# A change to a kernel

A Trainium2 kernel in raw Bass. Each change is traced through the code before it is run; then its result is given, and at the end why.

## The inputs

From the reference program:

~~~python
kernel_name = 'mk_prb_d1_jaxref_r8_406f87'
_drawn_inputs = setup_inputs
def setup_inputs(seed: int=0):
    np.random.seed(seed)
    _w = jnp.asarray
    def _L0_attn_setup():
        import jax, jax.numpy as jnp
        import numpy as np
        D_MODEL = 128
        H = 16
        BZ = 64
        key = jax.random.key(seed)
        ks = jax.random.split(key, 9)
        B, N = (4, 512)
        s = 1.0 / np.sqrt(D_MODEL)
        x = jax.random.normal(ks[0], (B, N, D_MODEL), jnp.float32)
        Wq = jax.random.normal(ks[1], (D_MODEL, D_MODEL), jnp.float32) * s
        Wk = jax.random.normal(ks[2], (D_MODEL, D_MODEL), jnp.float32) * s
        Wv = jax.random.normal(ks[3], (D_MODEL, D_MODEL), jnp.float32) * s
        Wo = jax.random.normal(ks[4], (D_MODEL, D_MODEL), jnp.float32) * s
        bq = jax.random.normal(ks[5], (D_MODEL,), jnp.float32) * 0.01
        bk = jax.random.normal(ks[6], (D_MODEL,), jnp.float32) * 0.01
        bv = jax.random.normal(ks[7], (D_MODEL,), jnp.float32) * 0.01
        bo = jax.random.normal(ks[8], (D_MODEL,), jnp.float32) * 0.01
        return {'x': x, 'Wq': Wq, 'bq': bq, 'Wk': Wk, 'bk': bk, 'Wv': Wv, 'bv': bv, 'Wo': Wo, 'bo': bo}
    _L0_attn_in = _L0_attn_setup()
    def _L0_ffn_setup():
        import jax, jax.numpy as jnp
        import numpy as np
        BS, L, D = (4, 256, 128)
        H, E, K = (8, 16, 2)
        HD = D // H
        I = 512 // H
        key = jax.random.key(seed)
        ks = jax.random.split(key, 10)
        s = lambda k, shp, fan: jax.random.normal(k, shp, jnp.float32) / np.sqrt(fan)
        return {'x': jax.random.normal(ks[0], (BS, L, D), jnp.float32), 'Wm': s(ks[1], (D, D), D), 'bm': jnp.zeros((D,), jnp.float32), 'expert_emb': jax.random.normal(ks[2], (HD, E), jnp.float32), 'W1': s(ks[3], (E, HD, I), HD), 'b1': jnp.zeros((E, I), jnp.float32), 'W2': s(ks[4], (E, I, HD), I), 'b2': jnp.zeros((E, HD), jnp.float32), 'Wo': s(ks[5], (D, D), D), 'bo': jnp.zeros((D,), jnp.float32)}
    _L0_ffn_in = _L0_ffn_setup()
    _d = {'L0_attn_x': _L0_attn_in['x'], 'L0_attn_Wq': _L0_attn_in['Wq'], 'L0_attn_bq': _L0_attn_in['bq'], 'L0_attn_Wk': _L0_attn_in['Wk'], 'L0_attn_bk': _L0_attn_in['bk'], 'L0_attn_Wv': _L0_attn_in['Wv'], 'L0_attn_bv': _L0_attn_in['bv'], 'L0_attn_Wo': _L0_attn_in['Wo'], 'L0_attn_bo': _L0_attn_in['bo'], 'L0_ffn_Wm': _L0_ffn_in['Wm'], 'L0_ffn_bm': _L0_ffn_in['bm'], 'L0_ffn_expert_emb': _L0_ffn_in['expert_emb'], 'L0_ffn_W1': _L0_ffn_in['W1'], 'L0_ffn_b1': _L0_ffn_in['b1'], 'L0_ffn_W2': _L0_ffn_in['W2'], 'L0_ffn_b2': _L0_ffn_in['b2'], 'L0_ffn_Wo': _L0_ffn_in['Wo'], 'L0_ffn_bo': _L0_ffn_in['bo']}
    _x0 = _d['L0_attn_x']
    _d['L0_attn_x'] = jax.random.normal(jax.random.fold_in(jax.random.key(seed), 1), (16, 512, 128), dtype=_x0.dtype)
    del _x0
    return _d
def setup_inputs(seed=0):
    import zlib
    import numpy as np
    out = dict(_drawn_inputs(seed))
    spreads = {'L0_ffn_bm': (0.0, 0.1),
     'L0_ffn_b1': (0.0, 0.1),
     'L0_ffn_b2': (0.0, 0.1),
     'L0_ffn_bo': (0.0, 0.1)}
    factors = {'L0_attn_bq': 38.231, 'L0_attn_bk': 64.0, 'L0_attn_bv': 5.843, 'L0_attn_bo': 6.164}
    for name, (base, spread) in spreads.items():
        noise = np.random.default_rng([zlib.crc32(name.encode()), seed]).standard_normal(out[name].shape)
        drawn = base * np.exp(spread * noise) if base else spread * noise
        out[name] = jnp.asarray(drawn.astype(out[name].dtype))
    for name, factor in factors.items():
        out[name] = (out[name] * factor).astype(out[name].dtype)
    return out
~~~

## The kernel

This version passes the check below. Parts that the changes do not touch are left out, as marked.

~~~python
from contextlib import ExitStack
import concourse.bass as bass
from concourse import mybir
F32 = mybir.dt.float32
BF16 = mybir.dt.bfloat16
U32 = mybir.dt.uint32
ALU = mybir.AluOpType
ACT = mybir.ActivationFunctionType
AX = mybir.AxisListType
B, N, D = 16, 512, 128
P = 128
NT = N // P
AH, AD = 16, 8
NG = AH // 2
BZ = 64
NBK = N // BZ
FH, FD = 8, 16
NE, HID = 16, 64
NTILE = NE * HID // P
# ... lines 20 to 26 stand in the diff
FFN_ROWS = len(TERMS) * FD
GATE_ROWS = 3 * NE
BIG = 3.0e38
HEAD_ORDER = [0, 2, 4, 6, 1, 3, 5, 7]
GROUPS = FH * NTILE // 2
# ... lines 32 to 34 left out
PAIR_WIDTH = sum(UNIT_WIDTH)
# ... lines 36 to 40 left out
def key_range(i):
    if i == 0:
        return 0, N
# ... lines 44 to 55 stand in the diff
class Count:
    def __init__(self):
        self.base, self.n = 0, 0
    def up(self, k=1):
        self.n += k
        return self.base + self.n
    @property
    def now(self):
        return self.base + self.n
# ... lines 65 to 79 stand in the diff
def program(nc, x, wq, bq, wk, bk, wv, bv, wo_a, wm, bm, emb, w1b1, w2, b2, wo_f, bo_a, bo_f,
            ident_d, gate_spread_d, head_sum_d, den_spread_d, rank_d, minus_d, out):
    with ExitStack() as ctx:
# ... lines 83 to 86 left out
        def sem(name):
            return ctx.enter_context(nc.semaphore(name))
        wq_sb, wk_sb, wv_sb, wm_sb, wof_sb = (sb(n, [P, D]) for n in ("wq", "wk", "wv", "wm", "wof"))
# ... lines 90 to 125 left out
        q_parts, k_parts, t_parts, g_parts = (sb(n, [P, 3, N], BF16) for n in
                                              ("q_parts", "k_parts", "t_parts", "g_parts"))
# ... lines 128 to 133 left out
        q_st = sb("q_st", [P, NG, N], BF16)
        k_st = sb("k_st", [P, 2, NG, N], BF16)
        k_dg = sb("k_dg", [P, NG, 2 * N], BF16)
        v_dg = sb("v_dg", [P, NBK, NG, 32])
# ... lines 138 to 148 left out
        u_bank, g_bank, s_bank, c_bank = (ps(n, [P, N]) for n in ("u_bank", "g_bank", "s_bank", "c_bank"))
        const_in = sem("const_in")
        made = sem("made")
        w1_split = sem("w1_split")
        w1_in = sem("w1_in")
        x_in, xr_in = sem("x_in"), sem("xr_in")
# ... lines 155 to 161 stand in the diff
        ring_full, ring_free = sem("ring_full"), sem("ring_free")
        u_full, u_free = sem("u_full"), sem("u_free")
        g_full, g_free = sem("g_full"), sem("g_free")
        s_full, s_free = sem("s_full"), sem("s_free")
        c_full, c_free = sem("c_full"), sem("c_free")
        hid_ready, gated_ready, prob_ready = sem("hid_ready"), sem("gated_ready"), sem("prob_ready")
        comb_ready, o_ready, on_ready = sem("comb_ready"), sem("o_ready"), sem("on_ready")
        k_turn, kd_in, halves_added = sem("k_turn"), sem("kd_in"), sem("halves_added")
        xb_ready, y_out = sem("xb_ready"), sem("y_out")
        dve_done, act_done, pool_done = sem("dve_done"), sem("act_done"), sem("pool_done")
        x_rows = x.rearrange("(b t p) d -> b p t d", p=P, t=NT)
        out_rows = out.rearrange("(b t p) d -> b p t d", p=P, t=NT)
        loads = [
            (wm_sb[:, :], wm), (ident[:, :], ident_d), (wq_sb[:, :], wq), (wk_sb[:, :], wk),
# ... lines 176 to 186 left out
        def _(sp):
            x_used, xr_used, c_seen, ring_seen = Count(), Count(), Count(), Count()
            q_s, k_s, t_s, g_s, m_s = Count(), Count(), Count(), Count(), Count()
            counts = [x_used, xr_used, c_seen, ring_seen, q_s, k_s, t_s, g_s, m_s]
            def load_x(b):
# ... lines 192 to 221 stand in the diff
                        r = HALF * ab + AD * s
                        sp.dma_start(k_dg[r:r + AD, :, N * ab:N * (ab + 1)],
                                     k_turned[HALF * ab:HALF * (ab + 1), part, :]).then_inc(kd_in, 16)
            def place_max():
                for h in range(2):
                    sp.wait_ge(m_split, m_s.up())
                    for ab in range(2):
                        for part in range(3):
                            r = HALF * ab + QK_ROWS + part
                            sp.dma_start(q_st[r:r + 1, 4 * h:4 * h + 4, :],
                                         m_parts[:, h, part, HALF * ab:HALF * (ab + 1)]).then_inc(m_in, 16)
                ring_seen.up(GROUPS + 2 * NG)
            def store(b):
                sp.wait_ge(c_free, c_seen.up(OUT_C))
                sp.dma_start(out_rows[b], y[:, :, :]).then_inc(y_out, 16)
            def prologue():
                load_x(0)
                for dst, src in loads:
                    sp.dma_start(dst, src).then_inc(const_in, 16)
                sp.wait_ge(made, N_MADE)
                for ab in range(2):
                    r = HALF * ab + QK_ROWS
                    sp.dma_start(k_dg[r:r + 3, :, N * ab:N * (ab + 1)], minus_d).then_inc(w1_in, 16)
                sp.wait_ge(w1_split, 1)
                for s, (_, part) in enumerate(TERMS):
                    sp.dma_start(w1_st[FD * s:FD * (s + 1), :], w1parts[0:FD, part, :]).then_inc(w1_in, 16)
# ... lines 248 to 279 stand in the diff
            def power():
                pool.wait_ge(var_ready, var_s.up())
                nc.gpsimd.tensor_tensor(rstd[:, :], var_eps[:, :], minus_half[:, :], ALU.pow).then_inc(rstd_ready, 1)
            zeros = zero_col[:, :].broadcast_to([P, N])
            def split(src, parts, done):
                link(nc.gpsimd.tensor_tensor(parts[:, 0, :], src, zeros, ALU.add))
                link(nc.gpsimd.tensor_tensor(qk_tmp[:, :], src, parts[:, 0, :], ALU.subtract))
# ... lines 287 to 313 stand in the diff
                nc.gpsimd.memset(q_st[:, :, :].bitcast(U32), 0).then_inc(made, 1)
                nc.gpsimd.memset(k_st[:, :, :, :].bitcast(U32), 0).then_inc(made, 1)
                nc.gpsimd.memset(k_dg[:, :, :].bitcast(U32), 0).then_inc(made, 1)
                pool.wait_ge(const_in, 16 * len(loads))
                pool.wait_ge(made, N_MADE)
# ... lines 319 to 341 stand in the diff
            ring_s, l2_s, g_s, s_s, c_s, o1_s = (Count() for _ in range(6))
            counts = [ring_s, l2_s, g_s, s_s, c_s, o1_s]
            def take_xnT():
                act.wait_ge(s_full, s_s.up())
                nc.scalar.activation(xnT[:, :], s_bank[:, :], ACT.Identity).then_inc(s_free, 1)
# ... lines 347 to 355 stand in the diff
                act.wait_ge(c_full, c_s.up())
                nc.scalar.activation(k32[:, :], c_bank[:, :], ACT.Identity, bias=bias3[:, 1:2]).then_inc(c_free, 1)
            def copy_gates(n):
                act.wait_ge(g_full, g_s.up())
# ... lines 360 to 366 stand in the diff
                        if gi >= G_RING and gi % 2 == 0:
# ... lines 368 to 389 stand in the diff
                        at = n * UNIT_WIDTH[0]
# ... lines 391 to 410 stand in the diff
            step = Count()
            x_s, r_s, sf, cf, uf, gf, pz_s = (Count() for _ in range(7))
            m_s, t_s, g_s, t_in_s, g_in_s, m_in_s, xb_s, y_s, comb_s, v_s, o_s = (Count() for _ in range(11))
            counts = [step, x_s, r_s, sf, cf, uf, gf, pz_s, m_s, t_s, g_s, t_in_s, g_in_s, m_in_s, xb_s, y_s,
                      comb_s, v_s, o_s]
            def link(ins):
                ins.then_inc(dve_done, 1)
                dve.wait_ge(dve_done, step.up())
# ... lines 419 to 423 left out
            def norm_stats():
                dve.wait_ge(x_in, x_s.up(16))
                for j in range(NT):
                    ins = nc.vector.bn_stats(stats[:, j, :], xt[:, j, :])
                link(ins)
                nc.vector.tensor_copy(idle[:, :], bias3[:, 0:1])
                for j in range(NT):
                    ins = nc.vector.bn_aggr(mean_var[:, j, :], stats[:, j, :])
                link(ins)
                nc.vector.tensor_scalar(var_eps[:, :], mean_var[:, :, 1], EPS, None, ALU.add).then_inc(var_ready, 1)
            def normalise():
                dve.wait_ge(rstd_ready, r_s.up())
                for j in range(NT):
                    ins = nc.vector.tensor_scalar(xn[:, j, :], xt[:, j, :], mean_var[:, j, 0:1], rstd[:, j:j + 1],
                                                  ALU.subtract, ALU.mult)
                ins.then_inc(xn_ready, 1)
# ... lines 440 to 445 stand in the diff
                split(t32[:, :], t_parts, dve_tmp[:, :], t_split)
                dve.wait_ge(t_split, t_s.up())
            R = NT * FH // 4
            def by_expert(t):
                return t[:, :].rearrange("p (r e h) -> p r h e", r=R, h=4)
# ... lines 451 to 461 stand in the diff
                        link(nc.vector.scalar_tensor_tensor(c1[:, :], z[:, :], 0.0, rank[:, :], ALU.is_equal, ALU.mult))
                    else:
                        link(nc.vector.scalar_tensor_tensor(z2[:, :], one1[:, :], -BIG, z[:, :], ALU.mult, ALU.add))
                        link(nc.vector.tensor_reduce(per_head(1, False), by_expert(z2), AX.X, ALU.max))
                        link(nc.vector.tensor_tensor(by_expert(one2), by_expert(z2), per_head(1), ALU.is_equal))
                        link(nc.vector.tensor_tensor(c1[:, :], one2[:, :], rank[:, :], ALU.mult))
                    link(nc.vector.tensor_reduce(per_head(2 + n, False), by_expert(c1), AX.X, ALU.max))
                    link(nc.vector.tensor_tensor(by_expert(one), by_expert(c1), per_head(2 + n), ALU.is_equal))
                link(nc.vector.tensor_tensor(c1[:, :], one1[:, :], one2[:, :], ALU.add))
                dve.wait_ge(pz_ready, pz_s.up())
                link(nc.vector.tensor_reduce(per_head(4, False), by_expert(pz), AX.X, ALU.add))
                link(nc.vector.reciprocal(top[:, 5, :], top[:, 4, :]))
                link(nc.vector.tensor_tensor(z2[:, :], pz[:, :], c1[:, :], ALU.mult))
                nc.vector.tensor_tensor(by_expert(c1), by_expert(z2), per_head(5), ALU.mult).then_inc(gate_ready, 1)
            def take_gates():
                dve.wait_ge(s_full, sf.up())
                nc.vector.tensor_copy(gT32[:, :], s_bank[:, :]).then_inc(s_free, 1)
                dve.wait_ge(s_free, sf.now)
                wait(dve, g_in, g_in_s.now)
                g_in_s.up(16 * 6)
                split(gT32[:, :], g_parts, dve_tmp[:, :], g_split)
                dve.wait_ge(g_split, g_s.up())
            def take_v():
                dve.wait_ge(s_full, sf.up())
                for m in range(NBK):
                    for ab in range(2):
                        rows = slice(HALF * ab, HALF * (ab + 1))
                        src = s_bank[rows, m * HALF:(m + 1) * HALF].rearrange("p (g d) -> p g d", d=AD)
                        bias = bv_sb[rows, HALF * ab:HALF * (ab + 1)].rearrange("p (g d) -> p g d", d=AD)
                        ins = nc.vector.tensor_tensor(v_dg[rows, m, :, 16 * ab:16 * ab + AD], src, bias, ALU.add)
                ins.then_inc(s_free, 1)
            def take_max(g, c):
                bank, full, free, cnt = ((s_bank, s_full, s_free, sf), (c_bank, c_full, c_free, cf))[c % 2]
# ... lines 495 to 501 left out
            def take_mT(h):
                rows = slice(0, MXR)
                dve.wait_ge(s_full, sf.up())
                nc.vector.tensor_copy(mT32[:, :], s_bank[rows, 0:P]).then_inc(s_free, 1)
                dve.wait_ge(s_free, sf.now)
                wait(dve, m_in, m_in_s.now)
                m_in_s.up(16 * 6)
                split(mT32[:, :], m_parts[:, h, :, :], m_tmp[:, :], m_split)
                dve.wait_ge(m_split, m_s.up())
# ... lines 511 to 514 left out
            def take_comb():
                dve.wait_ge(c_full, cf.up())
                nc.vector.tensor_copy(combT[:, :], c_bank[:, :]).then_inc(c_free, 1)
            def take_o(grp):
                bank, full, free = ((u_bank, u_full, u_free), (g_bank, g_full, g_free))[grp]
                dve.wait_ge(full, uf.up() if grp == 0 else gf.now)
                nc.vector.tensor_copy(o_sb[:, grp, :], bank[:, :]).then_inc(free, 1)
            def normalise_o(grp):
                bank, full, free, cnt = ((c_bank, c_full, c_free, cf), (s_bank, s_full, s_free, sf))[grp]
                dve.wait_ge(full, cnt.up())
                nc.vector.reciprocal(rden[:, grp, :], bank[:, :]).then_inc(free, 1)
                dve.wait_ge(free, cnt.now)
                nc.vector.tensor_tensor(o_sb[:, grp, :], o_sb[:, grp, :], rden[:, grp, :], ALU.mult).then_inc(on_ready, 1)
            def finish():
                dve.wait_ge(xb_ready, xb_s.up())
                wait(dve, y_out, y_s.now)
                y_s.up(16)
# ... lines 532 to 538 stand in the diff
                        normalise_o(0)
                    if gi == 4:
                        if with_out:
                            take_o(1)
                        take_v()
                        if with_out:
# ... lines 545 to 550 stand in the diff
                    if gi >= LAG and (gi - LAG) % 2 == 0:
                        gate_half(half)
                        half += 1
                    for chunk in rest:
# ... lines 555 to 560 stand in the diff
                nc.vector.memset(v_dg[:, :, :, :], 0.0).then_inc(made, 1)
                nc.vector.memset(mx[0][:, :], 0.0)
                nc.vector.memset(mx[1][:, :], 0.0)
                dve.wait_ge(made, N_MADE)
                for ab in range(2):
                    rows = slice(HALF * ab, HALF * (ab + 1))
                    ins = nc.vector.memset(v_dg[rows, :, :, 16 * ab + AD:16 * ab + AD + 1], 1.0)
                link(ins)
                dve.wait_ge(const_in, 16 * len(loads))
                norm_stats()
                split(w1raw, w1parts, w1tmp, w1_split)
# ... lines 572 to 598 stand in the diff
                    normalise_o(0)
                    normalise_o(1)
                    finish()
            over_batches(dve, counts, prologue, body)
# ... lines 603 to 612 stand in the diff
            def turn_xn():
                pe.wait_ge(xn_ready, xn_s.up())
                claim(s_free, s_uses)
# ... lines 616 to 629 stand in the diff
                ins.then_inc(s_full, 1)
            def turn_gates():
                pe.wait_ge(gate_ready, gate_s.up())
                claim(s_free, s_uses)
# ... lines 634 to 636 left out
            def values():
                claim(s_free, s_uses)
                for m in range(NBK):
                    for ab in range(2):
                        ins = mm(s_bank[HALF * ab:HALF * (ab + 1), m * HALF:(m + 1) * HALF],
                                 xnT[:, m * BZ:(m + 1) * BZ], wv_sb[:, HALF * ab:HALF * (ab + 1)], start=True, stop=True)
                ins.then_inc(s_full, 1)
            def score_chunk(g, c):
                bank, full, free, uses = ((s_bank, s_full, s_free, s_uses), (c_bank, c_full, c_free, c_uses))[c % 2]
                claim(free, uses)
                for i, col in CHUNKS[c]:
                    lo, hi = key_range(i)
                    for ab in range(2):
                        ins = mm(bank[HALF * ab:HALF * (ab + 1), col:col + hi - lo],
                                 q_st[:, g, i * BZ:(i + 1) * BZ], k_st[:, ab, g, lo:hi], start=True, stop=True)
                ins.then_inc(full, 1)
            def turn_max(h):
                pe.wait_ge(c_free, c_uses.now)
                claim(s_free, s_uses)
                nc.tensor.transpose(s_bank[:, 0:P], mx[h][:, :], ident[:, :]).then_inc(s_full, 1)
            def hidden(gi):
                h = HEAD_ORDER[gi // 4]
                for a in range(2):
                    t = 2 * (gi % 4) + a
                    ins = mm(ring[:, gi % 2, a, :], w1_st[:, t * P:(t + 1) * P], t_st[:, h, :], start=True, stop=True)
                ins.then_inc(ring_full, 1)
            def second(n):
                h, u = HEAD_ORDER[n // 2], n % 2
                claim(g_free, g_uses)
                mm(g_bank[:, :], gate_spread[0:HALF + GATE_ROWS, 2 * (h % 2) + u, :], g_st[0:HALF + GATE_ROWS, h // 2, :],
                   start=True, stop=True).then_inc(g_full, 1)
                claim(u_free, u_uses)
                pe.wait_ge(hid_ready, hid_s.now + 2 * (n + 1))
# ... lines 670 to 674 left out
            def combine():
                pe.wait_ge(halves_added, added_s.up(FH))
                claim(c_free, c_uses)
                mm(c_bank[:, :], b2_sb[:, :], gT32[:, :], start=True, stop=False, skip_group_check=True)
                for group in range(2):
                    for q in range(4):
                        ins = mm(c_bank[32 * q:32 * (q + 1), :], head_sum[:, group, :], gated[:, 8 * group + 2 * q, :],
                                 start=False, stop=(group == 1), skip_group_check=True)
                ins.then_inc(c_full, 1)
# ... lines 684 to 691 left out
            def attend(grp, ms):
# ... lines 693 to 695 left out
                for m in ms:
                    for lo, width in query_runs(m):
                        n = next(k for k in range(2) if m in [a for a, _ in UNITS[k]])
# ... lines 699 to 706 left out
            def spread_den(grp):
                bank, full, free, uses = ((c_bank, c_full, c_free, c_uses), (s_bank, s_full, s_free, s_uses))[grp]
                claim(free, uses)
                pe.wait_ge((u_free, g_free)[grp], (u_uses, g_uses)[grp].now)
                mm(bank[:, :], den_spread[:, :], o_sb[:, grp, :], start=True, stop=True).then_inc(full, 1)
            def project_out():
                claim(c_free, c_uses)
                pe.wait_ge(on_ready, on_s.up(2))
                for j in range(NT):
                    tok = slice(j * P, (j + 1) * P)
                    mm(c_bank[:, tok], combT[:, tok], wof_sb[:, :], start=True, stop=False)
# ... lines 718 to 724 stand in the diff
                        if gi == 0:
                            pe.wait_ge(t_in, t_in_s.up(16 * len(TERMS)))
                        if gi < 2:
                            if with_out:
                                pe.wait_ge(prob_ready, prob_s.now + gi - 1)
                        else:
                            pe.wait_ge(hid_ready, hid_s.now + gi - 1)
                        hidden(gi)
                    if with_out:
                        if gi < 4:
                            attend(1, [2 * gi, 2 * gi + 1])
                            if gi == 0:
                                spread_den(0)
                        if gi == OUT_AT:
                            project_out()
                    if gi == 4:
                        values()
                        if with_out:
                            spread_den(1)
# ... lines 744 to 750 stand in the diff
                    if gi >= LAG and (gi - LAG) % 2 == 0:
                        second(half)
                        half += 1
                    for chunk in rest:
# ... lines 755 to 760 stand in the diff
                pe.wait_ge(made, N_MADE)
                turn_xn()
# ... lines 763 to 774 stand in the diff
                    for n in range(2):
                        if g == 0:
                            pe.wait_ge(hid_ready, hid_s.now + n - 1)
# ... lines 778 to 796 stand in the diff
                        attend(0, [2 * (g - 4), 2 * (g - 4) + 1])
# ... lines 798 to 804 stand in the diff
                    spread_den(0)
                    spread_den(1)
                    project_out()
            over_batches(pe, counts, prologue, body)
def kernel(**inputs):
# ... lines 810 to 816 left out
    def pair_cols(w):
        return w.reshape(-1, NG, 2, AD).transpose(0, 2, 3, 1).reshape(-1, D)
    wv = a["L0_attn_Wv"].reshape(D, NG, 2, AD).transpose(0, 2, 1, 3).reshape(D, D)
    bv = a["L0_attn_bv"].reshape(NG, 2, AD).transpose(1, 0, 2).reshape(1, D)
    wo_a = _np.zeros((4, 2, 16, 2, D), f32)
    wo_a[:, :, :AD] = a["L0_attn_Wo"].reshape(2, 4, 2, AD, D).transpose(1, 2, 3, 0, 4)
# ... lines 823 to 826 left out
    for hp in range(FH // 2):
        for ab in range(2):
            emb[:, hp, ab, ab, :, hp] = a["L0_ffn_expert_emb"]
            b2[ab, :, hp, hp, ab, :] = a["L0_ffn_b2"]
# ... lines 831 to 835 left out
    gate_spread = _np.zeros((2, HALF, 2, 2, NE // 2, FD), _ml.bfloat16)
    for ab in range(2):
        for part in range(3):
            for e in range(NE):
                gate_spread[ab, NE * part + e, ab, e // 8, e % 8, :] = 1
    head_sum = _np.zeros((NE // 2, FD, 2, 2, FD), f32)
    for o in range(FD):
        for ab in range(2):
            head_sum[:, o, ab, ab, o] = 1
    den_spread = _np.zeros((8, 16, 8, 16), f32)
    for k in range(8):
        den_spread[k, AD, k, :] = 1
    arrays = {
        "x": a["L0_attn_x"].reshape(B * N, D),
# ... lines 850 to 857 left out
        "minus": _np.full((3, NG * N), -1, _ml.bfloat16),
# ... lines 859 to 865 left out
    args.append(nc.dram_tensor("out_0", (B * N, D), _mybir.dt.from_np(_np.dtype("float32")), kind="ExternalOutput").ap())
    program(nc, *args)
    r = _run(nc, [feed], core_ids=[0])
    return r.results[0]["out_0"].reshape(B, N, D)
~~~

## The check

Each version is built for the chip and then run in the instruction-level simulator with its race detector on. The run must end, and the outputs must be finite and agree with the reference within bounds. A version can fail by a data race, a semaphore race, a deadlock, NaN or inf, wrong values, a read of memory that it has not written, or a refusal by the build. The simulator fills memory that was never written with NaN and refuses most reads of bytes that still belong to an earlier tile. The race detector takes semaphore waits and drains, with what follows from them, as order. Queue order serves between TensorE's matmuls and transposes, except in the row-tile case below; on another engine it does not order a compute instruction's write after an earlier compute instruction's read, whatever the distance. It also counts as data races, when nothing orders them, two engines on one PSUM bank and 32-partition quadrant, reads included; two matmuls from different row tiles of one tiling mode into one bank and quadrant; and two Pool instructions in which different Q7 cores both read or both write the same 16 partitions, the cores being counted from each operand's start partition. A wait on an engine's compute instruction covers its earlier compute instructions. Most reads of SBUF or PSUM bytes last written under another tensor's name are refused, padding included.

## Change 1, to the kernel above

~~~diff
--- before.py
+++ after.py
@@ -20,7 +20,7 @@
 EPS = 1e-5
 SCALE = float(AD) ** -0.5
 TERMS = [(0, 0), (0, 1), (0, 2), (1, 0), (1, 1), (2, 0)]
-QK_DMAS = 4 * len(TERMS)
+HEAD_DMAS = 2 * len(TERMS)
 MXR = NG * NBK // 2
 QK_ROWS = len(TERMS) * AD
 HALF = 64
@@ -44,12 +44,15 @@
     return BZ * (i - 1), BZ * min(i + 2, NBK)
 CHUNKS = [[(0, 0)], [(1, 0), (2, 192), (7, 384)], [(3, 0), (4, 192)], [(5, 0), (6, 192)]]
 REDUCES = [[(0, 0, 1, 512)], [(1, 0, 2, 192), (7, 384, 1, 128)], [(3, 0, 2, 192)], [(5, 0, 2, 192)]]
-FIRST_CHUNK = 8
-MAX_AT = (21, GROUPS + 1)
+FIRST_CHUNK = 6
+MAX_AT = (19, GROUPS - 1)
 LAG = 5
 OUT_AT = 8
-PREP_S, PREP_C, OUT_S, OUT_C = 3, 3, 1, 2
-GELU_S, GELU_C, SUM_C = 2 * NG + 3, 2 * NG, 1
+STATS_AT, NORM_AT = 12, 17
+TURN_AT = GROUPS - 2
+T_AT, Q_AT, K_AT = GROUPS, GROUPS + 2, GROUPS + 3
+OUT_S, CHUNK_S, GATES_S = 1, 2 * NG + 2, 1
+OUT_C, CHUNK_C, SUM_C = 2, 2 * NG, 1
 def chunks_at(gi):
     here = [k for k in range(4 * NG) if FIRST_CHUNK + 3 * k // 4 == gi]
     return here[:1], here[1:]
@@ -65,15 +68,16 @@
 def over_batches(eng, counts, prologue, body):
     prologue()
     before = [c.n for c in counts]
-    body(0, True)
+    body(0, True, True)
     per = [c.n - k for c, k in zip(counts, before)]
-    with eng.Fori(1, B - 1, 1) as b:
+    with eng.Fori(1, B - 2, 1) as b:
         for c, k, p in zip(counts, before, per):
             c.base, c.n = b * p + k, 0
-        body(b, True)
+        body(b, True, True)
     for c, k, p in zip(counts, before, per):
-        c.base, c.n = (B - 1) * p + k, 0
-    body(B - 1, False)
+        c.base, c.n = (B - 2) * p + k, 0
+    body(B - 2, True, False)
+    body(B - 1, False, False)
 def wait(eng, sem, value):
     if not (isinstance(value, int) and value <= 0):
         eng.wait_ge(sem, value)
@@ -155,7 +159,7 @@
         var_ready, rstd_ready, xn_ready = sem("var_ready"), sem("rstd_ready"), sem("xn_ready")
         q_split, k_split = sem("q_split"), sem("k_split")
         t_split, g_split, m_split = sem("t_split"), sem("g_split"), sem("m_split")
-        t_in, g_in, qk_in, m_in = sem("t_in"), sem("g_in"), sem("qk_in"), sem("m_in")
+        t_in, g_in, q_in, k_in, m_in = (sem(n) for n in ("t_in", "g_in", "q_in", "k_in", "m_in"))
         pz_ready = sem("pz_ready")
         gate_ready = sem("gate_ready")
         v_ready = sem("v_ready")
@@ -192,30 +196,32 @@
                 wait(sp, xn_ready, x_used.now)
                 x_used.up()
                 sp.dma_start(xt[:, :, :], x_rows[b]).then_inc(x_in, 16)
-            def restack_ffn():
+            def restack_t():
                 sp.wait_ge(t_split, t_s.up())
                 for s, (part, _) in enumerate(TERMS):
                     sp.dma_start(t_st[FD * s:FD * (s + 1), :, :], t_parts[:, part, :]).then_inc(t_in, 16)
+            def restack_k():
+                sp.wait_ge(k_split, k_s.up())
+                for ab in range(2):
+                    for s, (_, part) in enumerate(TERMS):
+                        r = HALF * ab + AD * s
+                        sp.dma_start(k_st[r:r + AD, ab, :, :],
+                                     k_parts[HALF * ab:HALF * (ab + 1), part, :]).then_inc(k_in, 16)
+            def restack_g():
                 sp.wait_ge(g_split, g_s.up())
                 for ab in range(2):
                     for part in range(3):
                         r = HALF * ab + NE * part
                         sp.dma_start(g_st[r:r + NE, :, :],
                                      g_parts[HALF * ab:HALF * (ab + 1), part, :]).then_inc(g_in, 16)
-            def restack_qk():
+            def restack_q():
                 wait(sp, ring_full, ring_seen.now)
                 sp.wait_ge(q_split, q_s.up())
                 for ab in range(2):
                     for s, (part, _) in enumerate(TERMS):
                         r = HALF * ab + AD * s
                         sp.dma_start(q_st[r:r + AD, :, :],
-                                     q_parts[HALF * ab:HALF * (ab + 1), part, :]).then_inc(qk_in, 16)
-                sp.wait_ge(k_split, k_s.up())
-                for ab in range(2):
-                    for s, (_, part) in enumerate(TERMS):
-                        r = HALF * ab + AD * s
-                        sp.dma_start(k_st[r:r + AD, ab, :, :],
-                                     k_parts[HALF * ab:HALF * (ab + 1), part, :]).then_inc(qk_in, 16)
+                                     q_parts[HALF * ab:HALF * (ab + 1), part, :]).then_inc(q_in, 16)
                 sp.wait_ge(k_turn, k_s.now)
                 for ab in range(2):
                     for s, (_, part) in enumerate(TERMS):
@@ -248,32 +254,36 @@
                 for part in range(3):
                     r = FFN_ROWS + part
                     sp.dma_start(w1_st[r:r + 1, :], w1parts[FD:FD + 1, part, :]).then_inc(w1_in, 16)
-                restack_ffn()
-                restack_qk()
+                load_x(1)
+                restack_t()
+                restack_k()
+                restack_g()
+                restack_q()
                 place_max()
-                c_seen.up(PREP_C + GELU_C)
-            def body(b, more):
-                if more:
-                    load_x(b + 1)
+                c_seen.up(3 + CHUNK_C + 3)
+            def body(b, more, more2):
+                if more2:
+                    load_x(b + 2)
                 wait(sp, xb_ready, xr_used.now)
                 xr_used.up()
                 sp.dma_start(xr[:, :, :], x_rows[b]).then_inc(xr_in, 16)
+                if more:
+                    restack_t()
+                    restack_k()
+                    restack_g()
+                    restack_q()
                 c_seen.up(SUM_C)
-                if more:
-                    restack_ffn()
-                    restack_qk()
-                    c_seen.up(PREP_C)
                 store(b)
                 if more:
                     place_max()
-                    c_seen.up(GELU_C)
+                    c_seen.up(CHUNK_C + (3 if more2 else 0))
             over_batches(sp, counts, prologue, body)
             sp.wait_ge(y_out, 16 * B)
         @block.gpsimd
         def _(pool):
             step = Count()
-            var_s, q_s, k_s, xr_s, q_in_s, c_s, kd_in_s, u_s = (Count() for _ in range(8))
-            counts = [step, var_s, q_s, k_s, xr_s, q_in_s, c_s, kd_in_s, u_s]
+            var_s, q_s, k_s, xr_s, q_in_s, k_in_s, c_s, kd_in_s, u_s = (Count() for _ in range(9))
+            counts = [step, var_s, q_s, k_s, xr_s, q_in_s, k_in_s, c_s, kd_in_s, u_s]
             def link(ins):
                 ins.then_inc(pool_done, 1)
                 pool.wait_ge(pool_done, step.up())
@@ -287,27 +297,32 @@
                 link(nc.gpsimd.tensor_tensor(parts[:, 1, :], qk_tmp[:, :], zeros, ALU.add))
                 nc.gpsimd.tensor_tensor(parts[:, 2, :], qk_tmp[:, :], parts[:, 1, :], ALU.subtract).then_inc(done, 1)
             def split_qk():
-                wait(pool, qk_in, q_in_s.now)
-                q_in_s.up(QK_DMAS * 16)
-                pool.wait_ge(c_free, c_s.up(2))
+                wait(pool, q_in, q_in_s.now)
+                q_in_s.up(HEAD_DMAS * 16)
+                pool.wait_ge(c_free, c_s.up())
                 split(q32[:, :], q_parts, q_split)
                 pool.wait_ge(q_split, q_s.up())
+                wait(pool, k_in, k_in_s.now)
+                k_in_s.up(HEAD_DMAS * 16)
                 pool.wait_ge(c_free, c_s.up())
                 split(k32[:, :], k_parts, k_split)
                 pool.wait_ge(k_split, k_s.up())
                 wait(pool, kd_in, kd_in_s.now)
-                kd_in_s.up(16 * 2 * len(TERMS))
+                kd_in_s.up(HEAD_DMAS * 16)
                 for part in range(3):
                     ins = nc.gpsimd.tensor_tensor(
                         k_turned[:, part, :].rearrange("p (k m) -> p m k", m=NBK),
                         k_parts[:, part, :].rearrange("p (m k) -> p m k", m=NBK),
                         zero_col[:, :].unsqueeze(2).broadcast_to([P, NBK, BZ]), ALU.add)
                 ins.then_inc(k_turn, 1)
-            def add_halves():
+            def gelu_phase(early):
                 for j in range(FH):
                     pool.wait_ge(u_free, u_s.up(2))
                     nc.gpsimd.tensor_tensor(gated[:, 2 * j, :], gated[:, 2 * j, :], gated[:, 2 * j + 1, :],
                                             ALU.add).then_inc(halves_added, 1)
+                    if early and j == 1:
+                        power()
+                c_s.up(CHUNK_C + (1 if early else 0))
             def prologue():
                 nc.gpsimd.memset(zero_col[:, :], 0.0).then_inc(made, 1)
                 nc.gpsimd.memset(minus_half[:, :], -0.5).then_inc(made, 1)
@@ -319,23 +334,20 @@
                 nc.gpsimd.tensor_tensor(bo_sb[:, :], bo_two[:, 0, :], bo_two[:, 1, :], ALU.add).then_inc(made, 1)
                 pool.wait_ge(made, N_MADE + 1)
                 power()
+                c_s.up()
                 split_qk()
-                c_s.up(GELU_C)
-                add_halves()
-            def body(b, more):
-                if more:
-                    power()
+                gelu_phase(True)
+            def body(b, more, more2):
                 pool.wait_ge(xr_in, xr_s.up(16))
                 pool.wait_ge(c_free, c_s.now)
                 for j in range(NT):
                     ins = nc.gpsimd.tensor_tensor(xb[:, j, :], xr[:, j, :], bo_sb[:, :], ALU.add)
                 ins.then_inc(xb_ready, 1)
-                c_s.up(SUM_C)
                 if more:
                     split_qk()
-                    c_s.up(OUT_C + GELU_C)
+                    c_s.up(SUM_C + OUT_C)
                     u_s.up()
-                    add_halves()
+                    gelu_phase(more2)
             over_batches(pool, counts, prologue, body)
         @block.scalar
         def _(act):
@@ -347,9 +359,8 @@
             def gate_exp():
                 act.wait_ge(s_free, s_s.up())
                 nc.scalar.activation(pz[:, :], z[:, :], ACT.Exp).then_inc(pz_ready, 1)
-                s_s.up()
             def take_q():
-                act.wait_ge(c_full, c_s.up(2))
+                act.wait_ge(c_full, c_s.up())
                 nc.scalar.activation(q32[:, :], c_bank[:, :], ACT.Identity, bias=bq_scaled[:, :],
                                      scale=SCALE).then_inc(c_free, 1)
             def take_k():
@@ -360,7 +371,9 @@
                 if n >= 2:
                     act.wait_ge(u_free, l2_s.now + n - 1)
                 nc.scalar.activation(gates[:, n % 2, :], g_bank[:, :], ACT.Identity).then_inc(g_free, 1)
-            def gelu_phase():
+            def gelu_phase(early):
+                s_s.up(CHUNK_S)
+                c_s.up(CHUNK_C)
                 for gi in range(GROUPS + LAG):
                     if gi < GROUPS:
                         act.wait_ge(ring_full, ring_s.up())
@@ -368,22 +381,29 @@
                             act.wait_ge(u_full, l2_s.now + (gi - G_RING) // 2 + 1)
                         nc.scalar.activation(hid[:, gi % G_RING, :, :], ring[:, gi % 2, :, :],
                                              ACT.Gelu).then_inc(hid_ready, 1)
+                    if early and gi == TURN_AT:
+                        take_xnT()
                     if gi >= LAG and (gi - LAG) % 2 == 0:
                         copy_gates((gi - LAG) // 2)
+                    if early and gi == Q_AT:
+                        c_s.up()
+                        take_q()
+                    if early and gi == K_AT:
+                        take_k()
                 l2_s.up(2 * FH)
-                s_s.up(GELU_S)
-                c_s.up(GELU_C)
+                s_s.up()
             def prologue():
                 act.wait_ge(const_in, 16 * len(loads))
                 nc.scalar.mul(bq_scaled[:, :], bias3[:, 0:1], SCALE).then_inc(act_done, 1)
                 act.wait_ge(act_done, 1)
                 take_xnT()
                 gate_exp()
+                s_s.up(GATES_S)
+                c_s.up()
                 take_q()
                 take_k()
-                gelu_phase()
-            def body(b, more):
-                c_s.up(SUM_C)
+                gelu_phase(True)
+            def body(b, more, more2):
                 for g in range(NG):
                     for n in range(2):
                         act.wait_ge(ring_full, ring_s.up())
@@ -391,20 +411,15 @@
                         src = ring[:, n, :, :].rearrange("p a n -> p (a n)")[:, 0:UNIT_WIDTH[n]]
                         nc.scalar.activation(prob_half[g // 4][:, g % 4, at:at + UNIT_WIDTH[n]], src,
                                              ACT.Exp).then_inc(prob_ready, 1)
-                    if more and g == 0:
-                        take_xnT()
-                    if more and g == 4:
-                        take_q()
-                    if more and g == 5:
+                    if more and g == 1:
                         gate_exp()
-                    if more and g == 6:
-                        take_k()
+                c_s.up(SUM_C)
                 if more:
-                    s_s.up(OUT_S)
+                    s_s.up(GATES_S + OUT_S)
                     c_s.up(OUT_C)
                     l2_s.up()
                     g_s.up()
-                    gelu_phase()
+                    gelu_phase(more2)
             over_batches(act, counts, prologue, body)
         @block.vector
         def _(dve):
@@ -440,6 +455,7 @@
             def take_t():
                 dve.wait_ge(c_full, cf.up())
                 nc.vector.tensor_scalar(t32[:, :], c_bank[:, :], bias3[:, 2:3], None, ALU.add).then_inc(c_free, 1)
+            def split_t():
                 dve.wait_ge(c_free, cf.now)
                 wait(dve, t_in, t_in_s.now)
                 t_in_s.up(16 * len(TERMS))
@@ -451,11 +467,12 @@
             def per_head(k, spread=True):
                 v = top[:, k, :].rearrange("p (r h) -> p r h", h=4)
                 return v.unsqueeze(3).broadcast_to([P, R, 4, NE]) if spread else v
-            def route():
+            def take_logits():
                 dve.wait_ge(s_full, sf.up())
                 zp = s_bank[:, :].rearrange("p (r e h) -> p r h e", r=R, h=4)
                 link(nc.vector.tensor_reduce(per_head(0, False), zp, AX.X, ALU.max))
                 nc.vector.tensor_tensor(by_expert(z), zp, per_head(0), ALU.subtract).then_inc(s_free, 1)
+            def route():
                 dve.wait_ge(s_free, sf.now)
                 for n, (zz, one) in enumerate([(z, one1), (z2, one2)]):
                     if n == 0:
@@ -532,7 +549,7 @@
                 dve.wait_ge(c_full, cf.up())
                 nc.vector.tensor_tensor(y[:, :, :].rearrange("p t d -> p (t d)"), c_bank[:, :],
                                         xb[:, :, :].rearrange("p t d -> p (t d)"), ALU.add).then_inc(c_free, 1)
-            def gelu_phase(with_out):
+            def gelu_phase(with_out, early):
                 half = 0
                 for gi in range(GROUPS + LAG):
                     if with_out and gi == 0:
@@ -545,6 +562,12 @@
                             normalise_o(1)
                     if with_out and gi == OUT_AT:
                         finish()
+                    if early and gi == STATS_AT:
+                        norm_stats()
+                    if early and gi == NORM_AT:
+                        normalise()
+                    if early and gi == TURN_AT:
+                        sf.up()
                     first, rest = chunks_at(gi)
                     for chunk in first:
                         take_max(chunk // 4, chunk % 4)
@@ -555,6 +578,10 @@
                         take_max(chunk // 4, chunk % 4)
                     if gi in MAX_AT:
                         take_mT(MAX_AT.index(gi))
+                    if early and gi == T_AT:
+                        take_t()
+                if early:
+                    take_logits()
             def prologue():
                 nc.vector.memset(t_st[:, :, :], 1.0).then_inc(made, 1)
                 nc.vector.memset(g_st[:, :, :].bitcast(U32), 0).then_inc(made, 1)
@@ -572,27 +599,23 @@
                 normalise()
                 sf.up()
                 take_t()
+                split_t()
+                take_logits()
                 route()
-                cf.up()
                 take_gates()
-                cf.up()
-                gelu_phase(False)
-            def body(b, more):
+                cf.up(2)
+                gelu_phase(False, True)
+            def body(b, more, more2):
                 if more:
-                    norm_stats()
-                    normalise()
+                    split_t()
+                    route()
+                    cf.up(2)
                 take_comb()
-                if more:
-                    sf.up()
-                    take_t()
-                    route()
-                    cf.up()
                 take_o(0)
                 if more:
                     take_gates()
-                    cf.up()
                     gf.up()
-                    gelu_phase(True)
+                    gelu_phase(True, more2)
                 else:
                     gf.up()
                     take_o(1)
@@ -603,10 +626,11 @@
         @block.tensor
         def _(pe):
             mm = nc.tensor.matmul
+            xnT_at, t_at = [None], [None]
             xn_s, s_uses, c_uses, u_uses, g_uses, ring_uses = (Count() for _ in range(6))
-            gate_s, hid_s, prob_s, added_s, t_in_s, g_in_s, qk_s, m_s, kd_s, on_s = (Count() for _ in range(10))
+            gate_s, hid_s, prob_s, added_s, t_in_s, g_in_s, q_s, k_s, m_s, kd_s, on_s = (Count() for _ in range(11))
             counts = [xn_s, s_uses, c_uses, u_uses, g_uses, ring_uses, gate_s, hid_s, prob_s, added_s, t_in_s, g_in_s,
-                      qk_s, m_s, kd_s, on_s]
+                      q_s, k_s, m_s, kd_s, on_s]
             def claim(free, uses):
                 wait(pe, free, uses.now)
                 uses.up()
@@ -616,14 +640,16 @@
                 for j in range(NT):
                     ins = nc.tensor.transpose(s_bank[:, j * P:(j + 1) * P], xn[:, j, :], ident[:, :])
                 ins.then_inc(s_full, 1)
+                xnT_at[0] = s_uses.now
+            def project_t():
+                pe.wait_ge(s_free, xnT_at[0])
+                project(wm_sb, c_bank, c_free, c_uses, c_full)
+                t_at[0] = c_uses.now
             def project(weight, bank, free, uses, full):
                 claim(free, uses)
                 mm(bank[:, :], weight[:, :], xnT[:, :], start=True, stop=True).then_inc(full, 1)
-            def project_t():
-                wait(pe, s_free, s_uses.now)
-                project(wm_sb, c_bank, c_free, c_uses, c_full)
             def logits():
-                pe.wait_ge(c_free, c_uses.now)
+                pe.wait_ge(c_free, t_at[0])
                 claim(s_free, s_uses)
                 for j in range(NT):
                     ins = mm(s_bank[:, j * P:(j + 1) * P], t32[:, j * P:(j + 1) * P], emb_sb[:, :], start=True, stop=True)
@@ -718,7 +744,7 @@
                     for grp in range(2):
                         ins = mm(c_bank[:, tok], o_sb[:, grp, tok], woa_sb[:, grp, :], start=False, stop=(grp == 1))
                 ins.then_inc(c_full, 1)
-            def gelu_phase(with_out):
+            def gelu_phase(with_out, early):
                 half = 0
                 for gi in range(GROUPS + LAG):
                     if gi < GROUPS:
@@ -744,7 +770,10 @@
                     if gi == LAG:
                         pe.wait_ge(g_in, g_in_s.up(16 * 6))
                     if gi == FIRST_CHUNK:
-                        pe.wait_ge(qk_in, qk_s.up(16 * QK_DMAS))
+                        pe.wait_ge(k_in, k_s.up(16 * HEAD_DMAS))
+                        pe.wait_ge(q_in, q_s.up(16 * HEAD_DMAS))
+                    if early and gi == TURN_AT:
+                        turn_xn()
                     first, rest = chunks_at(gi)
                     for chunk in first:
                         score_chunk(chunk // 4, chunk % 4)
@@ -755,6 +784,14 @@
                         score_chunk(chunk // 4, chunk % 4)
                     if gi in MAX_AT:
                         turn_max(MAX_AT.index(gi))
+                    if early and gi == T_AT:
+                        project_t()
+                    if early and gi == Q_AT:
+                        project(wq_sb, c_bank, c_free, c_uses, c_full)
+                    if early and gi == K_AT:
+                        project(wk_sb, c_bank, c_free, c_uses, c_full)
+                if early:
+                    logits()
                 hid_s.up(GROUPS)
             def prologue():
                 pe.wait_ge(const_in, 16 * len(loads))
@@ -763,12 +800,12 @@
                 project_t()
                 logits()
                 project(wq_sb, c_bank, c_free, c_uses, c_full)
+                project(wk_sb, c_bank, c_free, c_uses, c_full)
                 turn_gates()
-                project(wk_sb, c_bank, c_free, c_uses, c_full)
                 pe.wait_ge(w1_in, 16 * 11)
-                gelu_phase(False)
-            def body(b, more):
-                pe.wait_ge(kd_in, kd_s.up(16 * 2 * len(TERMS)))
+                gelu_phase(False, True)
+            def body(b, more, more2):
+                pe.wait_ge(kd_in, kd_s.up(16 * HEAD_DMAS))
                 for g in range(NG):
                     if g % 4 == 0:
                         pe.wait_ge(m_in, m_s.up(16 * 6))
@@ -778,19 +815,8 @@
                         else:
                             pe.wait_ge(prob_ready, prob_s.now + 2 * g + n - 1)
                         shifted(g, n)
-                    if g == 0:
+                    if g == 1:
                         combine()
-                    if more:
-                        if g == 0:
-                            turn_xn()
-                        if g == 1:
-                            project_t()
-                        if g == 2:
-                            logits()
-                        if g == 3:
-                            project(wq_sb, c_bank, c_free, c_uses, c_full)
-                        if g == 5:
-                            project(wk_sb, c_bank, c_free, c_uses, c_full)
                     if g >= 4:
                         if g == 4:
                             pe.wait_ge(prob_ready, prob_s.now + 8)
@@ -798,7 +824,7 @@
                 prob_s.up(2 * NG)
                 if more:
                     turn_gates()
-                    gelu_phase(True)
+                    gelu_phase(True, more2)
                 else:
                     pe.wait_ge(prob_ready, prob_s.now)
                     attend(1, range(NBK))
~~~

### Trace

1. The diff in order.
   - `QK_DMAS` becomes `HEAD_DMAS = 2 * len(TERMS)` = 12.
   - `FIRST_CHUNK` goes from 8 to 6, and `MAX_AT` becomes (19, 31). New step constants are added (12, 17, 30, 32, 34, 35), as are new skip counts for `s_*` and `c_*`.
   - `over_batches`: loop to B-2, then two peeled bodies, with a `more2` flag.
   - `qk_in` splits into `q_in` and `k_in`.
   - SP: restacks are split and reordered, x is loaded two batches ahead, `c_seen` skips are new.
   - Pool: `power` moves inside the gelu phase, with new `c_s` skips.
   - ACT: `take_xnT`, `take_q`, `take_k` move into the gelu phase.
   - DVE: `take_t`/`split_t` and `take_logits`/`route` are separated; norm moves to gi 12 and 17.
   - PE: `turn_xn`, the projections and `logits` move late in the gelu phase; `combine` moves to g == 1.

2. Constants. NTILE = 16*64/128 = 8, so GROUPS = 8*8/2 = 32, and gi runs 0 to 36. Chunk k sits at `FIRST_CHUNK + 3 * k // 4`: k=0 and 1 at gi 6, k=2 at 7, k=3 at 8, k=15 at 17, k=31 at 29. `MAX_AT` 19 and 31 come after the chunks of their halves (17 and 29).

3. New DMA semaphores. `restack_q` issues 2*6 = 12 DMAs on `q_in`, `restack_k` 12 on `k_in`; PE waits 16*12 on each. Pool waits the previous 192 before rewriting `q_parts` and `k_parts`. The counts agree.

4. Does `restack_k`, now ahead of the `ring_full` wait, overwrite `k_st` under a reader? The printed reader is `score_chunk`, last at gi 29. K is projected at gi 35 on PE; `take_k` waits that `c_full`, Pool waits `take_k`'s `c_free`, and SP waits `k_split`. That chain closes it for the printed reader; the body of `shifted` is left out. `k_dg` and `q_st` writes remain behind `wait(sp, ring_full, ring_seen.now)`.

5. `t_st` against `hidden`: the last read is at gi 31. `project_t` is at gi 32, `split_t` waits `c_free` of `take_t`, and `restack_t` waits `t_split`. Closed.

6. s_bank counts. Prologue: xnT 1, logits 2, gates 3. Gelu: values 4, sixteen chunks and the first turned max reach 21; `turn_xn` at gi 30 is 22; max 1 at gi 31 is 23; logits 24. ACT: after 3, `s_s.up(CHUNK_S)` with 18 gives 21, and `take_xnT` waits 22. The final `s_s.up()` gives 23, and body `gate_exp` waits `s_free` 24. DVE does `sf.up()` at gi 30 and `take_mT` at 31. Consistent.

7. Can the early chain stall? Pool's `power` runs after j == 1, needing gate halves n = 0 to 3, the last at gi 11. DVE `norm_stats` is at 12 and `normalise` at 17; PE waits `xn_ready` at 30. `load_x(1)` is issued in the prologue, and `load_x(b + 2)` waits `xn_ready` for the batch before. No cycle appears.

8. c_bank counts through the prologue: t 1, q 2, k 3; sixteen odd chunks reach 19; early t 20, q 21, k 22. ACT: 3, then `c_s.up(CHUNK_C)` 19, `c_s.up()` 20, `take_q` 21, `take_k` 22. Pool: 3 + 16 + 1 = 20, then 21 and 22 in `split_qk`. SP: `c_seen.up(3 + CHUNK_C + 3)` = 22. All agree.

9. c_bank in body 0. PE order: `combine` at g == 1; `spread_den(0)` at gi 0; then the gelu steps. At gi 6, `rest` holds k = 1, and `c % 2` = 1 selects c_bank. `project_out` comes at `gi == OUT_AT`, which is 8, before that step's chunks. So the c_bank uses are combine 23, den 24, chunk 1 25, output projection 26.
   DVE follows that order: `take_comb` 23, `normalise_o(0)` at gi 0 24, `take_max` of chunk 1 at gi 6 25, `finish` at gi 8 26. DVE counts each itself with `cf.up()`, so it does not go astray. The increment inside `take_max` is in left-out lines, but PE's `claim(c_free, c_uses)` needs one release per chunk for the later uses to proceed.

10. Does SP's store still wait for `finish`? `store` has `sp.wait_ge(c_free, c_seen.up(OUT_C))`. In body 0, `c_seen` is 22, `c_seen.up(SUM_C)` makes 23, and OUT_C = 2 makes 25. By step 9 the 25th release is the maximum of chunk 1; `finish`, which writes `y` and increments `c_free`, is the 26th. With `FIRST_CHUNK = 8` the first chunks followed `project_out` and the wait was exact. With 6, an odd chunk has slipped in front.

11. Does another wait cover it? SP waits before `store` concern `t_split`, `k_split`, `g_split`, `ring_full`, `q_split` and `k_turn`. All of these belong to preparation ahead of gi 6, whose chunks need `q_in`. None depends on `finish` of this body. On the other side, `finish` waits `xb_ready`, `wait(dve, y_out, y_s.now)` with value 0 in body 0, and `c_full` of `project_out`. None waits for the store just issued. So the DMA read of `y` and the DVE write of `y` are unordered. As the Trainium skill states for DMA, waits happen on the issuing sequencer before dispatch, so nothing later holds the transfer back.

12. Middle trip, b = 5: each body adds 1 + 2 + 16 + 3 = 22, so the same offset of one recurs. `finish` waits `y_out` for the previous store only, so the current pair stays unordered. At B-2, `more` is still true and the fault remains. At B-1 no chunks run: combine, den, projection make the wait exact.

13. Other users of the skipped count: ACT adds `OUT_C` without waiting in between, and Pool's body wait, `pool.wait_ge(c_free, c_s.now)`, lies past the whole previous gelu phase. In body 1 it is 42, above the 26 of `finish`. Only SP's store lands inside the interleaved span.

14. Kind of failure. In body 0 the early store may also read `y` before any write. Whichever comes first in time, the read and the write of `y` have no order on any schedule, so the race detector should report it in body 0. NaN or an unwritten read depends on timing and ranks second. The semaphore increments themselves are serialised by PE's claims, so a semaphore race is less likely. The forecast is a data race on `y` between the output DMA and `finish`.

Verdict before the run: it fails with a data race (chance of passing: 4 in 100).

### Result

The version read memory that it had not written, or went out of bounds.

~~~text
RuntimeError: Attempt to read data for sbuf tensor y (id: 71) accessed memory that's uninitialized
~~~

## Trying a fix

Step 10 found this fault: `store` waits for `c_free` at 25, which `FIRST_CHUNK = 6` turns into the release of chunk 1, ahead of `finish` at 26. The message names `y` as uninitialized, the early read step 14 foresaw. `OUT_AT = 6` restores order, with and without chunks.

~~~diff
--- before.py
+++ after.py
@@ -48,5 +48,5 @@
 MAX_AT = (19, GROUPS - 1)
 LAG = 5
-OUT_AT = 8
+OUT_AT = 6
 STATS_AT, NORM_AT = 12, 17
 TURN_AT = GROUPS - 2
~~~

At gi 6 PE now issues `project_out`, and DVE runs `finish`, before either handles a chunk. Body 0 counts combine 23, den 24, output 25, chunk 1 26, so `store` waits for `finish`; the totals stay 22. `normalise_o(1)` at gi 4 already supplies `on_ready`, and Pool makes `xb` before `split_qk`, so no cycle appears. The remaining risk is a second fault in later bodies, such as a left-out reader of `k_st`. Chance of passing: 86 in 100.

The patched version passed the check.

The pass confirms that `finish` in front of chunk 1 makes the store's unchanged count right; it was not run on a chip. The patch cures the fault and keeps `FIRST_CHUNK = 6`. It gives up two of the four gelu steps that lay between `normalise_o(1)` at gi 4 and `project_out` at gi 8. SP's count now holds only while `OUT_AT` is not above `FIRST_CHUNK`, which no printed line enforces.

## Why change 1 failed

The rule is the code's: a wait for a count on `c_free` covers the write of `y` only if the release it counts is the one that `finish` gives, or a later one. Before the change the first chunk stood at gi 8, behind `project_out` and `finish` in that step, so no chunk release could fill the count.

A chip would be harmed: the Trainium skill's DMA page puts semaphore waits on the issuing sequencer before dispatch, so nothing later holds the transfer back, and it could send old contents to `out` (not run).

The trace in hindsight. The forecast was wrong in kind, while steps 9 to 12 reached the true cause with the right numbers. Step 11 left SP's `xn_ready` and `xb_ready` waits off its list and put `k_turn` ahead of gi 6, though of the restack semaphores PE there waits only for `k_in` and `q_in`; neither slip changes its conclusion, since none of these waits depends on this body's `finish`.

Step 14 is the faulty one: "the race detector should report it in body 0. NaN or an unwritten read depends on timing and ranks second." It assumed, without checking, that the race report would come before the memory check.

The printed code shows that body 0 holds the first write of `y`, in `finish`. Between the release that SP counted and that write, DVE must still pass the gi 7 chunk and the `c_full` of `project_out`, which PE of the failing version issues at gi 8. SP needs only that release once its preparation waits are met. Of these `k_turn` is the last, and it follows the `k_split` that `restack_k` had already waited for before the q restack. So the early read was the likely first event, with no earlier batch's `y` to be found.

The lack of order named in steps 11 and 12 is real for later batches too, but the failing run did not get that far. The patched version restores the order in every body that runs chunks, since all share `OUT_AT`.

To carry over. When work that releases a shared bank moves ahead of a counted release, recount every wait on that semaphore across engines; if the early reader lands before the buffer's first write, expect an unwritten read before a race report.
